# A change to a kernel

A Trainium2 kernel in raw Bass. Each change is traced through the code before it is run; then its result is given, and at the end why.

## The inputs

From the reference program:

~~~python
kernel_name = 'mk_flamingo_gated_d2_seqx_r8_6e9c35'
~~~

The reference program's inputs, by name, type and shape:

~~~text
x: float32 [8, 128, 512]
ctx_4096: float32 [8, 128, 512]
mask_BxSxS2_bk0: bool [8, 128, 128]
g_xattn: float32 [2]
g_ffn: float32 [2]
L0_ffn_A_w: float32 [512, 512]
L0_ffn_B_w: float32 [512, 512]
L0_ffn_Wq_w: float32 [16, 512]
L0_ffn_keys: float32 [64, 16]
L1_xattn_position_bias: float32 [32, 128, 128]
L1_xattn_ln_weight: float32 [512]
L1_xattn_w_q: float32 [4096, 512]
L1_xattn_w_k: float32 [4096, 512]
L1_xattn_w_v: float32 [4096, 512]
L1_xattn_w_out: float32 [512, 4096]
L1_ffn_w1: int32 [5504, 64]
L1_ffn_s1: float32 [11008]
L1_ffn_w2: int32 [5504, 64]
L1_ffn_s2: float32 [11008]
L1_ffn_w3: int32 [5504, 64]
L1_ffn_s3: float32 [11008]
~~~

## The kernel

This version passes the check below. Parts that the changes do not touch are left out, as marked.

~~~python
from contextlib import ExitStack
import concourse.bass as bass
import concourse.mybir as mybir
F32 = mybir.dt.float32
F32R = mybir.dt.float32r
I32 = mybir.dt.int32
U8 = mybir.dt.uint8
ALU = mybir.AluOpType
ACT = mybir.ActivationFunctionType
AX = mybir.AxisListType
P = 128
B = 8
D = 512
DC = D // P
T = B * P
HALF = T // 2
HB = B // 2
NE, RANK, TOPK, RD = 64, 8, 16, 16
LORA_SCALE = 32 / TOPK
HEADS, DH = 32, 128
PAIRS = HEADS // 2
HID = 1376
HC = (HID + P - 1) // P
CHUNK = 2 * DC * P + D
SHIFTS = 10
EPS = 1e-5
FAR = 1e30
LOWEST = -3.0e38
TAKEN = -1.0e38
QK0, QK1, WV, WO = range(4)
BLK = 1024
(LN1_T, SIM, CONTEXT, LN2_T, ROUTE, EXPERTS, GATED_T, MIX, LN3_T) = range(9)
ORDER = [(LN1_T, 0), (LN1_T, 1), (SIM, 0), (SIM, 1), (CONTEXT, 0), (CONTEXT, 1), (LN2_T, 0), (ROUTE, 0),
         (LN2_T, 1), (ROUTE, 1), (EXPERTS, 0), (EXPERTS, 1), (GATED_T, 0), (GATED_T, 1), (MIX, 0),
         (MIX, 1), (LN3_T, 0), (LN3_T, 1)]
def gated_layers(nc, x, ctx, ctxT, mask, small, norm_w, wq_r, keysT, ab, weights, bias, words, scales, out):
    with ExitStack() as stack:
        def sb(name, shape, dt=F32):
            return stack.enter_context(nc.sbuf_tensor(name, shape, dt))
        def sem(name):
            return stack.enter_context(nc.semaphore(name))
        psum = stack.enter_context(nc.psum_tensor("psum", [P, 8, 512], F32))
        PS = [psum[:, i, :] for i in range(8)]
        X = sb("X", [P, B, D])
        XN = sb("XN", [P, B, D])
        xT_hi = sb("xT_hi", [P, DC, T], F32R)
        xT_lo = sb("xT_lo", [P, DC, T], F32R)
# ... lines 48 to 51 left out
        R = sb("R", [P, 19456], F32R)
# ... lines 53 to 56 left out
        stat = sb("stat", [P, B, 6])
# ... lines 58 to 72 left out
        def cut(t, at, *dims):
            n = 1
            for d in dims:
                n *= d
            v = t[:, at:at + n]
            if len(dims) == 2:
                v = v.rearrange("p (a b) -> p a b", a=dims[0])
            if len(dims) == 3:
                v = v.rearrange("p (a b c) -> p a b c", a=dims[0], b=dims[1])
            return v
# ... lines 83 to 89 left out
        def ab_part(half):
            def part(c):
                at = (8192, 12288)[c // 2] + 2048 * half + 1024 * (c % 2)
                return R[:, at:at + 1024]
            return part
# ... lines 95 to 104 left out
        def unit(u):
            return u % 2, u // 2
        V_FILLS = {0: (0, 1), 2: (6, 7)}
        O_FILLS = {1: range(2, 6), 3: range(8, 12)}
        def place(i, k, first):
            if first and k < 2:
                return k
            return k - 6 if i is PAIRS else k - 4
        def fills(i, k, first):
            return i * 12 + (place(i, k, first) + 1)
        def fill_bank(i, k, first):
            return 5 + place(i, k, first) % 3
        def half(h):
            return range(HB * h, HB * h + HB)
        def hid_bank(t, m):
            return (2 * t + m + 1) % 4
        f_hi, f_lo = R[:, 8192:8192 + CHUNK], R[:, 8192 + CHUNK:8192 + 2 * CHUNK]
        h_hi, h_lo = R[:, 0:1024], R[:, 1024:2048]
        rawT, rawC = cut(RAW1, 0, DC, T), cut(RAW2, 0, B, D)
        madd = cut(RAW2, 0, B, P)
        bm = [cut(RAW2, 1024, HB, P), cut(RAW2, 1536, HB, P)]
        S2 = cut(RAW2, 2048, HB, P)
        E = cut(RAW2, 2560, HB, P)
# ... lines 128 to 130 left out
        e0, s0 = XN[:, :, 0:P], XN[:, :, P:2 * P]
        y0 = cut(RAW2, 1024, HB, D)
        hbuf = [RAW2[:, 2560:3072], RAW2[:, 0:512]]
        fw = RAW1[:, 0:CHUNK + SHIFTS].bitcast(I32)
        fs = RAW1[:, 2048:2048 + CHUNK]
        fd = RAW2[:, 1024:1024 + CHUNK]
        nw = RAW2[:, 3584:4096]
        ld_x = [sem("ld_x0"), sem("ld_x1")]
        ld_small, ld_ctxT, ld_ctx, ld_ab, ld_mask, ld_bias = (
            sem(n) for n in ("ld_small", "ld_ctxT", "ld_ctx", "ld_ab", "ld_mask", "ld_bias"))
        ld_w = [sem(f"ld_w{i}") for i in range(4)]
        ident_ready = sem("ident_ready")
        const_hi, const_hi_v, const_lo_v, const_lo = (
# ... lines 144 to 157 left out
        w_ready = [sem(f"w_ready{i}") for i in range(4)]
        qk_done, qk_hi_s, qk_lo_s = sem("qk_done"), sem("qk_hi"), sem("qk_lo")
        sc_done, bm_ready, bm_free = sem("sc_done"), sem("bm_ready"), sem("bm_free")
        bm_summed = sem("bm_summed")
        max_s, nmx_s, exp_s, rs_s, p_s = (sem(n) for n in ("max_s", "nmx_s", "exp_s", "rs_s", "p_s"))
        pt_done, pt_hi_s, pt_lo_s = sem("pt_done"), sem("pt_hi"), sem("pt_lo")
        pv_done, pv_summed = sem("pv_done"), sem("pv_summed")
        at_hi_s, at_lo_s = sem("at_hi"), sem("at_lo")
        fill_done, v_hi_s, fill_free = sem("fill_done"), sem("v_hi"), sem("fill_free")
        ld_f, deq_s, f13_hi, f13_ready, f2_hi, f2_ready = (
            sem(n) for n in ("ld_f", "deq_s", "f13_hi", "f13_ready", "f2_hi", "f2_ready"))
        ab_done, silu_s, h_s, h_hi_s, h_lo_s = (
            sem(n) for n in ("ab_done", "silu_s", "h_s", "h_hi", "h_lo"))
        o_done, o_free = sem("o_done"), sem("o_free")
        stored = sem("stored")
        def grp(stage, b):
            return 1 + HB * ORDER.index((stage, b // HB)) + b % HB
        LAST0 = grp(LN3_T, B - 1)
        def bank(g):
            return (7, 6)[(g - grp(LN3_T, HB)) % 2] if grp(LN3_T, HB) <= g <= LAST0 else g % 8
        LN4 = LAST0 + 1
        block = stack.enter_context(nc.Block())
        @block.sync
        def _(sp):
# ... lines 182 to 200 left out
            with sp.Fori(1, PAIRS) as n:
                for k in (WV, QK0, QK1, WO):
                    sp.wait_ge(const_lo, 2 + DC)
                    sp.wait_ge(w_ready[k], n)
                    sp.dma_start(RAW1[:, k * BLK:(k + 1) * BLK],
                                 weights[bass.ds(n, 1), :, k * BLK:(k + 1) * BLK]).then_inc(ld_w[k], 16)
                sp.wait_ge(mask_ready, 1)
                sp.wait_ge(bm_ready, n * 4)
                sp.dma_start(bias_t, bias[bass.ds(n, 1)]).then_inc(ld_bias, 16)
            def load_chunk(j):
                sp.dma_start(fw, words[j]).then_inc(ld_f, 16)
                sp.dma_start(fs, scales[j]).then_inc(ld_f, 16)
            for k in range(4):
                sp.wait_ge(w_ready[k], PAIRS)
            load_chunk(0)
            with sp.Fori(1, HC) as j:
                sp.wait_ge(w_ready[WO], PAIRS)
                sp.wait_ge(deq_s, j * 7)
                load_chunk(bass.ds(j, 1))
            for b in range(B):
                sp.wait_ge(o_free, 4 + B * (HC - 1) + b + 1)
                sp.dma_start(out[b], X[:, b, :]).then_inc(stored, 16)
            sp.wait_ge(stored, 16 * B)
        @block.gpsimd
        def _(pool):
            pool.memset(ident[:], 0.0).then_inc(ident_ready, 1)
            pool.memset(mhalf[:], -0.5).then_inc(ident_ready, 1)
            pool.wait_ge(ident_ready, 2)
            pool.affine_select(out=ident[:], in_=ident[:], compare_op=ALU.not_equal, fill=1.0, base=0,
                               pattern=[[-1, P]], channel_multiplier=1).then_inc(ident_ready, 1)
            def const_lows(first, chunks, hi, lo, raw):
                for c in chunks:
                    pool.wait_ge(const_hi, first + c + 1)
                    pool.tensor_tensor(lo(c), raw(c), hi(c).bitcast(F32), ALU.subtract).then_inc(const_lo, 1)
            def inverse_root(n):
                for h in range(2):
                    o = slice(HB * h, HB * h + HB)
                    pool.wait_ge(stats_ready, 2 * n - 1 + h)
                    pool.tensor_tensor(rstd[:, o], vareps[:, o], mhalf[:, o], ALU.pow).then_inc(rstd_ready, 1)
            inverse_root(1)
            const_lows(2, (2, 3), lambda c: c_hi[:, 2 * c:2 * c + 2, :], lambda c: c_lo[:, 2 * c:2 * c + 2, :],
# ... lines 242 to 244 left out
            def weight_lo(k, n):
                pool.wait_ge(w_hi_s[k], n + 1)
                pool.tensor_tensor(w_lo[k], RAW1[:, k * BLK:(k + 1) * BLK], w_hi[k].bitcast(F32),
                                   ALU.subtract).then_inc(w_ready[k], 1)
            weight_lo(WV, 0)
            weight_lo(QK0, 0)
            for h in range(2):
                o = slice(HB * h, HB * h + HB)
                pool.wait_ge(stats_ready, 5 + h)
                pool.tensor_tensor(rstd[:, o], vareps[:, o], mhalf[:, o], ALU.pow).then_inc(rstd_ready, 1)
                pool.wait_ge(rms_in, 1 + h)
                pool.tensor_tensor(rms[:, o], vareps[:, o], mhalf[:, o], ALU.pow).then_inc(rms_ready, 1)
            pool.wait_ge(mask_ready, 1)
            pool.wait_ge(filled, grp(LN3_T, HB - 1) + 1)
            pool.sem_inc(bm_free, 2)
            def pair(i, more):
                pool.wait_ge(ld_bias, i * 16 + 16)
                for u in range(4):
                    h, t = unit(u)
                    pool.wait_ge(bm_free, i * 4 + (u + 1))
                    pool.tensor_tensor(bm[u % 2], madd[:, HB * t:HB * t + HB, :],
                                       bias_t[:, h:h + 1, :].broadcast_to([P, HB, P]),
                                       ALU.add).then_inc(bm_ready, 1)
                    if u == 0:
                        weight_lo(QK1, i)
                weight_lo(WO, i)
                if more:
                    weight_lo(QK0, i + 1)
                    weight_lo(WV, i + 1)
            with pool.Fori(0, PAIRS - 1) as i:
                pair(i, True)
            pair(PAIRS - 1, False)
            def lows(n):
                pool.wait_ge(f13_hi, n + 1)
                pool.tensor_tensor(f_lo[:, 0:2 * DC * P], fd[:, 0:2 * DC * P],
                                   f_hi[:, 0:2 * DC * P].bitcast(F32), ALU.subtract).then_inc(f13_ready, 1)
                pool.wait_ge(f2_hi, n + 1)
                pool.tensor_tensor(f_lo[:, 2 * DC * P:CHUNK], fd[:, 2 * DC * P:CHUNK],
                                   f_hi[:, 2 * DC * P:CHUNK].bitcast(F32), ALU.subtract).then_inc(f2_ready, 1)
            inverse_root(4)
            lows(0)
            with pool.Fori(1, HC) as j:
                lows(j)
        @block.scalar
        def _(act):
            def copy(o, i, **k):
                return act.activation(o, i, ACT.Copy, **k)
            act.wait_ge(ld_small, 48)
            act.activation(gate[:], par[:], ACT.Tanh).then_inc(gates_ready, 1)
            def normalise(n, h):
                act.wait_ge(nmr_ready, 2 * n - 1 + h)
                for b in range(HB * h, HB * h + HB):
                    act.activation(XN[:, b, :], X[:, b, :], ACT.Identity, bias=nmr[:, b:b + 1],
                                   scale=rstd[:, b:b + 1]).then_inc(xn_ready, 1)
            def hi_T(g, b, dst):
                act.wait_ge(filled, g + 1)
                copy(dst[:, :, b * P:(b + 1) * P], PS[bank(g)].rearrange("p (c t) -> p c t", c=DC)
                     ).then_inc(hi0, 1)
            act.wait_ge(filled, 1)
            normalise(1, 0)
            copy(g_hi, PS[0][:, 0:DC * NE].rearrange("p (c e) -> p c e", c=DC)).then_inc(hi0, 1)
            for b in range(HB):
                hi_T(grp(LN1_T, b), b, xT_hi)
# ... lines 308 to 316 left out
            for h in range(2):
# ... lines 318 to 321 left out
                for b in half(h):
                    act.wait_ge(rsum_ready, b + 1)
                    copy(p_hi[:, b, :], e0[:, b, :], scale=rsum[:, b:b + 1]).then_inc(p_hi0, 1)
            act.wait_ge(ld_ab, 16)
            for c in range(DC):
                copy(ab_part(0)(c), RAW1[:, c * 1024:(c + 1) * 1024]).then_inc(const_hi, 1)
            for h in range(2):
                normalise(2, h)
# ... lines 330 to 336 left out
            def weight_hi(k, n):
                act.wait_ge(ld_w[k], n * 16 + 16)
                copy(w_hi[k], RAW1[:, k * BLK:(k + 1) * BLK]).then_inc(w_hi_s[k], 1)
            weight_hi(WV, 0)
            weight_hi(QK0, 0)
            normalise(3, 0)
            for b in half(0):
                hi_T(grp(LN3_T, b), b, xT_hi)
            def pT(i, u):
                act.wait_ge(pt_done, i * 4 + u)
                copy(pT_hi, PS[2].rearrange("p (a b) -> p a b", a=HB)).then_inc(pt_hi_s, 1)
            def attended(i, u):
                h, t = unit((u - 1) % 4)
                act.wait_ge(pv_summed, i * 4 + u)
                copy(at_hi[:, h, HALF * t:HALF * t + HALF].rearrange("p (a b) -> p a b", a=HB), E
                     ).then_inc(at_hi_s, 1)
            def pair(i, first=False, last=False):
                def value(k):
                    act.wait_ge(fill_done, fills(i, k, first))
                    n = k if k < 2 else k - 4
                    copy(v_hi[:, 2 * n:2 * n + 2, :], PS[fill_bank(i, k, first)].rearrange("p (a b) -> p a b", a=2)
                         ).then_inc(v_hi_s, 1)
                if first:
                    value(V_FILLS[0][0])
                for u in range(4):
                    act.wait_ge(qk_done, i * 8 + (2 * u + 1))
                    copy(q_hi, PS[0]).then_inc(qk_hi_s, 1)
                    if u > 0 or not first:
                        pT(i, u)
                    if u == 0:
                        weight_hi(QK1, i)
                    elif u == 2:
                        weight_hi(WO, i)
                    elif u == 3 and not last:
                        weight_hi(QK0, i + 1)
                    act.wait_ge(qk_done, i * 8 + (2 * u + 2))
                    copy(k_hi, PS[1].rearrange("p (a b) -> p a b", a=HB)).then_inc(qk_hi_s, 1)
                    if first and u == 0:
                        normalise(3, 1)
                    if first and u == 1:
                        hi_T(grp(LN3_T, 4), 4, xT_hi)
                        hi_T(grp(LN3_T, 5), 5, xT_hi)
                    if u > 0 or not first:
                        attended(i, u)
                    if first and u == 1:
                        hi_T(grp(LN3_T, 6), 6, xT_hi)
                        hi_T(grp(LN3_T, 7), 7, xT_hi)
                    if u in V_FILLS and not (first and u == 0):
                        value(V_FILLS[u][0])
                    act.wait_ge(nmx_s, i * 4 + (u + 1))
                    for b in range(HB):
                        exped = act.activation(E[:, b, :], S2[:, b, :], ACT.Exp, bias=u_nmx[:, b:b + 1],
                                               accum_out=u_sum[:, b:b + 1])
                    exped.then_inc(exp_s, 1)
                    if u == 3 and not last:
                        weight_hi(WV, i + 1)
                    if u in V_FILLS:
                        value(V_FILLS[u][1])
            pair(0, first=True)
            with act.Fori(1, PAIRS - 1) as i:
                pair(i)
            pair(PAIRS - 1, last=True)
            pT(PAIRS, 0)
            attended(PAIRS, 0)
            def split_13(n):
                act.wait_ge(deq_s, n * 7 + 7)
                copy(f_hi[:, 0:2 * DC * P], fd[:, 0:2 * DC * P]).then_inc(f13_hi, 1)
            def split_2(n):
                copy(f_hi[:, 2 * DC * P:CHUNK], fd[:, 2 * DC * P:CHUNK]).then_inc(f2_hi, 1)
            for h in range(2):
                normalise(4, h)
                if h == 0:
                    split_13(0)
                    split_2(0)
                for b in range(HB * h, HB * h + HB):
                    hi_T(LN4 + b, b, xT_hi)
            act.preload_act_table(ACT.Silu)
            def chunk(j, more):
                for t in range(2):
                    act.wait_ge(ab_done, j * 4 + (2 * t + 1))
                    act.activation(hbuf[t], PS[hid_bank(t, 0)], ACT.Silu).then_inc(silu_s, 1)
                    act.wait_ge(h_s, j * 2 + (t + 1))
                    copy(h_hi[:, HALF * t:HALF * t + HALF], hbuf[t]).then_inc(h_hi_s, 1)
                if more:
                    act.wait_ge(ab_done, j * 4 + 4)
                    split_13(j + 1)
                    act.wait_ge(o_done, j * 8 + 8)
                    split_2(j + 1)
            with act.Fori(0, HC - 1) as j:
# ... lines 426 to 428 left out
        def _(dve):
            own = [0]
            def step(ins):
                own[0] += 1
                return ins.then_inc(v0, 1)
            def settle():
                dve.wait_ge(v0, own[0])
            def sub(o, a, b):
                return dve.tensor_tensor(o, a, b.bitcast(F32), ALU.subtract)
            his = [0]
            def lo_T(g, b, hi, lo):
                his[0] += 1
                dve.wait_ge(hi0, his[0])
                sub(lo[:, :, b * P:(b + 1) * P], PS[bank(g)].rearrange("p (c t) -> p c t", c=DC),
                    hi[:, :, b * P:(b + 1) * P]).then_inc(drained, 1)
            def norm_stats(h):
                o = slice(HB * h, HB * h + HB)
                for b in half(h):
                    step(dve.bn_stats(stat[:, b, :], X[:, b, :]))
                settle()
                for b in half(h):
                    step(dve.bn_aggr(mv[:, b, :], stat[:, b, :]))
                settle()
                dve.tensor_scalar(vareps[:, o], mv[:, o, 1], EPS, None, ALU.add).then_inc(stats_ready, 1)
            def norm_shift(n, h):
                o = slice(HB * h, HB * h + HB)
                dve.wait_ge(rstd_ready, 2 * n - 1 + h)
                dve.scalar_tensor_tensor(nmr[:, o], mv[:, o, 0], -1.0, rstd[:, o], ALU.mult, ALU.mult
                                         ).then_inc(nmr_ready, 1)
# ... lines 458 to 462 left out
            his[0] = 1
            sub(g_lo, PS[0][:, 0:DC * NE].rearrange("p (c e) -> p c e", c=DC), g_hi).then_inc(drained, 1)
            for b in range(B):
                lo_T(grp(LN1_T, b), b, xT_hi, xT_lo)
# ... lines 467 to 501 left out
            def add_in(g, b, k):
                dve.wait_ge(filled, g + 1)
                dve.scalar_tensor_tensor(X[:, b, :], PS[g % 8], gate[:, k:k + 1], X[:, b, :],
                                         ALU.mult, ALU.add).then_inc(drained, 1)
            def add_half_and_norm(stage, h, k, n):
                for b in half(h):
                    add_in(grp(stage, b), b, k)
                    if h == 1 and b == HB + 1:
                        norm_shift(n, 0)
                dve.wait_ge(drained, grp(stage, HB * h + HB - 1) + 1)
                norm_stats(h)
# ... lines 513 to 559 left out
            def rms_input(h):
                o = slice(HB * h, HB * h + HB)
                settle()
                step(dve.tensor_tensor(vareps[:, o], mv[:, o, 1], rstd[:, o], ALU.mult))
                settle()
                step(dve.tensor_tensor(vareps[:, o], vareps[:, o], rstd[:, o], ALU.mult))
                settle()
                dve.tensor_scalar(vareps[:, o], vareps[:, o], EPS, None, ALU.add).then_inc(rms_in, 1)
            def attention_residual(b):
                step(dve.scalar_tensor_tensor(X[:, b, :], XN[:, b, :], gate[:, 1:2], X[:, b, :],
                                              ALU.mult, ALU.add))
            def attention_input(b):
                dve.scalar_tensor_tensor(y0[:, b, :] if b < HB else XN[:, b, :], XN[:, b, :], rms[:, b:b + 1], nw,
                                         ALU.mult, ALU.mult).then_inc(y_ready, 1)
            dve.wait_ge(ld_mask, 32)
            dve.tensor_scalar(madd, mask8, -1.0, FAR, ALU.add, ALU.mult).then_inc(mask_ready, 1)
            step(dve.tensor_reduce(keep[:], mask8, AX.X, ALU.max))
            for b in half(0):
# ... lines 578 to 590 left out
            attention_input(3)
            add_in(grp(MIX, 7), 7, 2)
            dve.wait_ge(drained, grp(MIX, B - 1) + 1)
            for b in half(0):
                lo_T(grp(LN3_T, b), b, xT_hi, xT_lo)
            norm_stats(1)
            def dequantise(n):
                dve.wait_ge(ld_f, n * 32 + 32)
                W13 = slice(0, 2 * DC * P)
                w2 = fw[:, 2 * DC * P:CHUNK].rearrange("p (m r) -> p r m", r=4)
                for k in range(5):
                    part = fw[:, W13] if k == 0 else w2[:, k - 1, :]
                    s = CHUNK + 2 * k
                    dve.tensor_scalar(part, part, fw[:, s:s + 1], fw[:, s + 1:s + 2],
                                      ALU.logical_shift_left, ALU.arith_shift_right).then_inc(deq_s, 1)
                dve.wait_ge(deq_s, n * 7 + 5)
                dve.tensor_tensor(fd[:, W13], fw[:, W13], fs[:, W13], ALU.mult).then_inc(deq_s, 1)
                dve.tensor_tensor(fd[:, 2 * DC * P:CHUNK], fw[:, 2 * DC * P:CHUNK], fs[:, 2 * DC * P:CHUNK],
                                  ALU.mult).then_inc(deq_s, 1)
            def pT(i, u):
                dve.wait_ge(pt_hi_s, i * 4 + u)
                sub(pT_lo, PS[2].rearrange("p (a b) -> p a b", a=HB), pT_hi).then_inc(pt_lo_s, 1)
            def attended(i, u):
                h, t = unit((u - 1) % 4)
                at = slice(HALF * t, HALF * t + HALF)
                dve.wait_ge(pv_done, i * 4 + u)
                dve.tensor_reduce(E, sc.rearrange("p b (s q) -> p b q s", s=2), AX.X, ALU.add).then_inc(pv_summed, 1)
                dve.wait_ge(at_hi_s, i * 4 + u)
                sub(at_lo[:, h, at].rearrange("p (a b) -> p a b", a=HB), E,
                    at_hi[:, h, at].rearrange("p (a b) -> p a b", a=HB)).then_inc(at_lo_s, 1)
            def add_out(i, k, first=False):
                n = k + 2 if k < 6 else k - 8
                dve.wait_ge(fill_done, fills(i, k, first))
                dve.scalar_tensor_tensor(X[:, n, :], PS[fill_bank(i, k, first)], gate[:, 1:2], X[:, n, :],
                                         ALU.mult, ALU.add).then_inc(fill_free, 1)
            def pair(i, first=False, last=False):
                def value(k):
                    n = k if k < 2 else k - 4
                    dve.wait_ge(v_hi_s, i * 4 + (n + 1))
                    sub(v_lo[:, 2 * n:2 * n + 2, :], PS[fill_bank(i, k, first)].rearrange("p (a b) -> p a b", a=2),
                        v_hi[:, 2 * n:2 * n + 2, :]).then_inc(fill_free, 1)
                def maxima(u):
                    dve.wait_ge(sc_done, i * 4 + (u + 1))
# ... lines 634 to 641 left out
                    dve.wait_ge(max_s, i * 16 + (4 * u + 4))
                    dve.tensor_scalar(u_nmx[:], u_max[:], -1.0, None, ALU.mult).then_inc(nmx_s, 1)
                    dve.sem_inc(bm_free, 1)
                def normed(u):
                    t = unit(u)[1]
                    dve.wait_ge(exp_s, i * 4 + (u + 1))
                    dve.reciprocal(u_rs[:], u_sum[:]).then_inc(rs_s, 1)
                    dve.wait_ge(rs_s, i * 8 + (2 * u + 1))
                    dve.tensor_tensor(u_rs[:], u_rs[:], keep[:, HB * t:HB * t + HB], ALU.mult).then_inc(rs_s, 1)
                    dve.wait_ge(rs_s, i * 8 + (2 * u + 2))
                    dve.tensor_tensor(E, E, u_rs[:].rearrange("p (a o) -> p a o", o=1).broadcast_to([P, HB, P]),
                                      ALU.mult).then_inc(p_s, 1)
                if first:
                    value(V_FILLS[0][0])
                for u in range(4):
                    dve.wait_ge(qk_hi_s, i * 8 + (2 * u + 1))
                    sub(q_lo, PS[0], q_hi).then_inc(qk_lo_s, 1)
                    if first and u == 0:
                        norm_shift(3, 1)
                        rms_input(1)
                    if u > 0 or not first:
                        pT(i, u)
                    dve.wait_ge(qk_hi_s, i * 8 + (2 * u + 2))
                    sub(k_lo, PS[1].rearrange("p (a b) -> p a b", a=HB), k_hi).then_inc(qk_lo_s, 1)
                    if first and u == 1:
                        for b in (4, 5):
                            lo_T(grp(LN3_T, b), b, xT_hi, xT_lo)
                    if u > 0 or not first:
                        attended(i, u)
# ... lines 671 to 677 left out
                    if first and u == 0:
                        dve.wait_ge(xn_ready, 3 * B)
                        for b in half(1):
                            attention_residual(b)
                    for k in outs[1:2]:
                        add_out(i, k, first)
                    if u in V_FILLS and not (first and u == 0):
                        value(V_FILLS[u][0])
                    normed(u)
                    for k in outs[2:4]:
                        add_out(i, k, first)
                    if u in V_FILLS:
                        value(V_FILLS[u][1])
# ... lines 691 to 697 left out
                            attention_residual(b)
                        settle()
            pair(0, first=True)
            with dve.Fori(1, PAIRS - 1) as i:
                pair(i)
            pair(PAIRS - 1, last=True)
            pT(PAIRS, 0)
            dve.wait_ge(fill_free, 3 + 12 * PAIRS - 4)
            norm_stats(0)
            attended(PAIRS, 0)
            norm_shift(4, 0)
            dequantise(0)
            for k in O_FILLS[1]:
                add_out(PAIRS, k)
            dve.wait_ge(fill_free, 3 + 12 * PAIRS)
            norm_stats(1)
            for b in half(0):
                lo_T(LN4 + b, b, xT_hi, xT_lo)
            norm_shift(4, 1)
            for b in half(1):
                lo_T(LN4 + b, b, xT_hi, xT_lo)
            def hidden(j, t):
                dve.wait_ge(silu_s, j * 2 + (t + 1))
                dve.wait_ge(ab_done, j * 4 + (2 * t + 2))
                dve.tensor_tensor(hbuf[t], PS[hid_bank(t, 1)], hbuf[t], ALU.mult).then_inc(h_s, 1)
            def hidden_lo(j, t):
                dve.wait_ge(h_hi_s, j * 2 + (t + 1))
                at = slice(HALF * t, HALF * t + HALF)
                sub(h_lo[:, at], hbuf[t], h_hi[:, at]).then_inc(h_lo_s, 1)
            def chunk(j, more):
                if more:
                    dve.wait_ge(f13_ready, j + 1)
                    dve.wait_ge(f2_ready, j + 1)
                    dequantise(j + 1)
                hidden(j, 0)
                hidden_lo(j, 0)
                hidden(j, 1)
                hidden_lo(j, 1)
                for n in range(B):
                    dve.wait_ge(o_done, j * 8 + (n + 1))
                    dve.scalar_tensor_tensor(X[:, n, :], PS[4 + n % 4], gate[:, 3:4], X[:, n, :],
                                             ALU.mult, ALU.add).then_inc(o_free, 1)
            with dve.Fori(0, HC - 1) as j:
                chunk(j, True)
            chunk(HC - 1, False)
        @block.tensor
        def _(pe):
            def split_mm(o, wh, wl, mh, ml, first, last):
                pe.matmul(o, wh, mh, start=first, stop=False)
                pe.matmul(o, wh, ml, start=False, stop=False)
                return pe.matmul(o, wl, mh, start=False, stop=last)
            def claim(g):
                if g >= 8:
                    pe.wait_ge(drained, g - 7)
                if grp(LN3_T, HB + 2) <= g <= LAST0:
                    pe.wait_ge(drained, g - 1)
                return PS[bank(g)]
            def transpose_tile(g, b, src=XN):
                ps = claim(g)
                for c in range(DC):
                    last = pe.transpose(ps[:, c * P:(c + 1) * P], src[:, b, c * P:(c + 1) * P], ident[:])
                last.then_inc(filled, 1)
# ... lines 760 to 765 left out
            def product(g, ps, b, src_hi, src_lo, m_hi, m_lo):
                t = slice(b * P, (b + 1) * P)
                for c in range(DC):
                    last = split_mm(ps, src_hi[:, c, t], src_lo[:, c, t], m_hi(c), m_lo(c), c == 0, c == DC - 1)
                last.then_inc(filled, 1)
            def both_halves(g, ps, b, m):
                t = slice(b * P, (b + 1) * P)
                for c in range(DC):
                    pe.matmul(ps, xT_hi[:, c, t], m(c), start=c == 0, stop=False)
                    last = pe.matmul(ps, xT_lo[:, c, t], m(c), start=False, stop=c == DC - 1)
                last.then_inc(filled, 1)
# ... lines 777 to 817 left out
            def transpose_p(i, u):
                pe.wait_ge(p_s, i * 4 + u)
                for b in range(HB):
                    last = pe.transpose(PS[2][:, b * P:(b + 1) * P], E[:, b, :], ident[:])
                last.then_inc(pt_done, 1)
            def attend(i, u, first=False):
                h, t = unit((u - 1) % 4)
                v = slice(h * DH, (h + 1) * DH)
                pe.wait_ge(pt_lo_s, i * 4 + u)
                if h == 0:
                    pe.wait_ge(fill_free, 3 + fills(i, V_FILLS[2 * t][1], first))
                for b in range(HB):
                    n = HB * t + b
                    pe.matmul(sc[:, b, :], v_hi[:, n, v], pp[:, b, :], start=True, stop=False)
                    last = pe.matmul(sc[:, b, :], v_lo[:, n, v], pp[:, b, :], start=False, stop=True)
                last.then_inc(pv_done, 1)
            def output_tile(i, k, h, first=False):
                n = k + 2 if k < 6 else k - 8
                if h == 0:
                    pe.wait_ge(fill_free, fills(i, k, first))
                t = slice(n * P, (n + 1) * P)
                w = slice(h * D, (h + 1) * D)
                last = split_mm(PS[fill_bank(i, k, first)], at_hi[:, h, t], at_lo[:, h, t], w_hi[WO][:, w],
                                w_lo[WO][:, w], h == 0, h == 1)
                if h == 1:
                    last.then_inc(fill_done, 1)
            def pair(i, first=False):
                def project(u, s):
                    h, half_ = unit(u)
                    hi, lo = (xT_hi, xT_lo) if s == 0 else (cT_hi, cT_lo)
                    t = slice(HALF * half_, HALF * half_ + HALF)
                    for c in range(DC):
                        w = slice((s * DC + c) * P, (s * DC + c + 1) * P)
                        last = split_mm(PS[s], w_hi[h][:, w], w_lo[h][:, w], hi[:, c, t], lo[:, c, t],
                                        c == 0, c == DC - 1)
                    last.then_inc(qk_done, 1)
                def value(k, part):
                    a, cs = part // 2, range(DC // 2 * (part % 2), DC // 2 * (part % 2 + 1))
                    n = 2 * (k if k < 2 else k - 4) + a
                    if part == 0:
                        pe.wait_ge(fill_free, fills(i, k, first))
                    t = slice(n * P, (n + 1) * P)
                    for c in cs:
                        w = slice(c * 256, (c + 1) * 256)
                        last = split_mm(PS[fill_bank(i, k, first)][:, a * 256:(a + 1) * 256], cT_hi[:, c, t],
                                        cT_lo[:, c, t], w_hi[WV][:, w], w_lo[WV][:, w], c == 0, c == DC - 1)
                    if part == 3:
                        last.then_inc(fill_done, 1)
                def scores(u):
                    pe.wait_ge(qk_lo_s, i * 8 + (2 * u + 2))
                    if u > 0 or not first:
                        pe.wait_ge(pv_summed, i * 4 + u)
                    for b in range(HB):
                        t = slice(b * P, (b + 1) * P)
                        pe.matmul(sc[:, b, :], q_hi[:, t], kk[:, b, :], start=True, stop=False)
                        last = pe.matmul(sc[:, b, :], q_lo[:, t], kk[:, b, :], start=False, stop=True)
                    last.then_inc(sc_done, 1)
                def input_tile(b):
                    pe.wait_ge(y_ready, b + 1)
                    transpose_tile(grp(LN3_T, b), b)
                def row_fills(u, eighth):
                    if u in V_FILLS:
                        value(V_FILLS[u][eighth // 4], eighth % 4)
                    elif u == 3 or not first:
                        output_tile(i, O_FILLS[u][eighth // 2], eighth % 2, first)
# ... lines 883 to 887 left out
                for u in range(4):
# ... lines 889 to 896 left out
                    if first and u == 1:
                        pe.wait_ge(fill_free, 3 + fills(i, V_FILLS[0][1], first))
                        input_tile(4)
                        input_tile(5)
# ... lines 901 to 905 left out
                    if u == 0:
                        pe.wait_ge(w_ready[WV], i + 1)
                    if u == 1 and not first:
                        pe.wait_ge(at_lo_s, i * 4)
                    if u == 3:
                        pe.wait_ge(w_ready[WO], i + 1)
                        pe.wait_ge(at_lo_s, i * 4 + 2)
                    start, cut_at = (4, 6) if first and u == 0 else (0, 3)
                    for eighth in range(start, cut_at):
                        row_fills(u, eighth)
                    scores(u)
                    for eighth in range(cut_at, 8):
                        row_fills(u, eighth)
            pair(0, first=True)
            with pe.Fori(1, PAIRS) as i:
                pair(i)
            transpose_p(PAIRS, 0)
            attend(PAIRS, 0)
            pe.wait_ge(at_lo_s, 4 * PAIRS)
            for k in O_FILLS[1]:
                output_tile(PAIRS, k, 0)
                output_tile(PAIRS, k, 1)
            pe.wait_ge(fill_free, 3 + 12 * PAIRS)
            for b in half(0):
                pe.wait_ge(xn_ready, 3 * B + b + 1)
                transpose_tile(LN4 + b, b)
            pe.wait_ge(drained, LN4 + HB)
            pe.sem_inc(o_free, 4)
            def hidden(j, t):
                at = slice(HALF * t, HALF * t + HALF)
                for m in range(2):
                    for c in range(DC):
                        w = slice((m * DC + c) * P, (m * DC + c + 1) * P)
                        last = split_mm(PS[hid_bank(t, m)], f_hi[:, w], f_lo[:, w], xT_hi[:, c, at],
                                        xT_lo[:, c, at], c == 0, c == DC - 1)
                    last.then_inc(ab_done, 1)
            def out(j):
                pe.wait_ge(f2_ready, j + 1)
                for n in range(B):
                    if n % HB == 0:
                        pe.wait_ge(h_lo_s, j * 2 + (n // HB + 1))
                    pe.wait_ge(o_free, j * 8 + (n + 1))
                    t = slice(n * P, (n + 1) * P)
                    w = slice(2 * DC * P, CHUNK)
                    split_mm(PS[4 + n % 4], h_hi[:, t], h_lo[:, t], f_hi[:, w], f_lo[:, w], True, True
                             ).then_inc(o_done, 1)
            pe.wait_ge(f13_ready, 1)
            hidden(0, 0)
            for b in half(1):
                pe.wait_ge(xn_ready, 3 * B + b + 1)
                transpose_tile(LN4 + b, b)
            pe.wait_ge(drained, LN4 + B)
            hidden(0, 1)
            out(0)
            with pe.Fori(1, HC) as j:
                pe.wait_ge(f13_ready, j + 1)
                hidden(j, 0)
                hidden(j, 1)
                out(j)
# ... lines 965 to 981 left out
    def spread(packed, s, rows, cols):
        n = np.arange(rows * cols).reshape(rows, cols)
        return packed[n // 128, n % 64].T, s[n // 64].T
    words = np.zeros((HC, P, CHUNK + SHIFTS), np.int32)
    scales = np.zeros((HC, P, CHUNK), np.float32)
    def hidden_chunks(m):
        m = np.pad(m, ((0, 0), (0, HC * P - HID)))
        return m.reshape(DC, P, HC, P).transpose(2, 1, 0, 3).reshape(HC, P, DC * P)
    for at, n in ((0, "1"), (DC * P, "3")):
# ... lines 991 to 1009 left out
def kernel(**inputs):
    import numpy as np
    from concourse import bacc
    from concourse.bass_utils import run_bass_kernel_spmd
    arrays = _layouts(np, {k: np.asarray(v) for k, v in inputs.items()})
    nc = bacc.Bacc("TRN2", target_bir_lowering=False, num_devices=1)
    aps = {k: nc.dram_tensor(f"in_{k}", v.shape, mybir.dt.from_np(v.dtype), kind="ExternalInput").ap()
           for k, v in arrays.items()}
    out = nc.dram_tensor("out_x", (B, P, D), F32, kind="ExternalOutput").ap()
    gated_layers(nc, out=out, **aps)
    result = run_bass_kernel_spmd(nc, [{f"in_{k}": v for k, v in arrays.items()}], core_ids=[0])
    return result.results[0]["out_x"]
~~~

## The check

Each version is built for the chip and then run in the instruction-level simulator with its race detector on. The run must end, and the outputs must be finite and agree with the reference within bounds. A version can fail by a data race, a semaphore race, a deadlock, NaN or inf, wrong values, a read of memory that it has not written, or a refusal by the build. The simulator fills memory that was never written with NaN and refuses most reads of bytes that still belong to an earlier tile.

## Change 1, to the kernel above

~~~diff
--- before.py
+++ after.py
@@ -113,11 +113,18 @@
         def fills(i, k, first):
             return i * 12 + (place(i, k, first) + 1)
         def fill_bank(i, k, first):
-            return 5 + place(i, k, first) % 3
+            return 0 if i is PAIRS and k == 5 else 5 + place(i, k, first) % 3
         def half(h):
             return range(HB * h, HB * h + HB)
         def hid_bank(t, m):
             return (2 * t + m + 1) % 4
+        H_PARTS = {0: (0,), 1: (1, 2)}
+        def h_cols(q):
+            return slice(0, HALF) if q == 0 else slice(HALF + (q - 1) * HALF // 2, HALF + q * HALF // 2)
+        def in_half(q):
+            return slice(0, HALF) if q == 0 else slice((q - 1) * HALF // 2, q * HALF // 2)
+        def h_part(q):
+            return hbuf[min(q, 1)][:, in_half(q)]
         f_hi, f_lo = R[:, 8192:8192 + CHUNK], R[:, 8192 + CHUNK:8192 + 2 * CHUNK]
         h_hi, h_lo = R[:, 0:1024], R[:, 1024:2048]
         rawT, rawC = cut(RAW1, 0, DC, T), cut(RAW2, 0, B, D)
@@ -134,6 +141,7 @@
         fw = RAW1[:, 0:CHUNK + SHIFTS].bitcast(I32)
         fs = RAW1[:, 2048:2048 + CHUNK]
         fd = RAW2[:, 1024:1024 + CHUNK]
+        fd0 = XN[:, HB:B, :].rearrange("p b d -> p (b d)")[:, 0:CHUNK]
         nw = RAW2[:, 3584:4096]
         ld_x = [sem("ld_x0"), sem("ld_x1")]
         ld_small, ld_ctxT, ld_ctx, ld_ab, ld_mask, ld_bias = (
@@ -164,8 +172,8 @@
         pv_done, pv_summed = sem("pv_done"), sem("pv_summed")
         at_hi_s, at_lo_s = sem("at_hi"), sem("at_lo")
         fill_done, v_hi_s, fill_free = sem("fill_done"), sem("v_hi"), sem("fill_free")
-        ld_f, deq_s, f13_hi, f13_ready, f2_hi, f2_ready = (
-            sem(n) for n in ("ld_f", "deq_s", "f13_hi", "f13_ready", "f2_hi", "f2_ready"))
+        ld_words, ld_scales, deq_s, f13_hi, f13_ready, f2_hi, f2_ready = (
+            sem(n) for n in ("ld_words", "ld_scales", "deq_s", "f13_hi", "f13_ready", "f2_hi", "f2_ready"))
         ab_done, silu_s, h_s, h_hi_s, h_lo_s = (
             sem(n) for n in ("ab_done", "silu_s", "h_s", "h_hi", "h_lo"))
         o_done, o_free = sem("o_done"), sem("o_free")
@@ -207,16 +215,17 @@
                 sp.wait_ge(mask_ready, 1)
                 sp.wait_ge(bm_ready, n * 4)
                 sp.dma_start(bias_t, bias[bass.ds(n, 1)]).then_inc(ld_bias, 16)
-            def load_chunk(j):
-                sp.dma_start(fw, words[j]).then_inc(ld_f, 16)
-                sp.dma_start(fs, scales[j]).then_inc(ld_f, 16)
-            for k in range(4):
+            for k in (QK0, QK1):
                 sp.wait_ge(w_ready[k], PAIRS)
-            load_chunk(0)
+            sp.dma_start(fw, words[0]).then_inc(ld_words, 16)
+            for k in (WV, WO):
+                sp.wait_ge(w_ready[k], PAIRS)
+            sp.dma_start(fs, scales[0]).then_inc(ld_scales, 16)
             with sp.Fori(1, HC) as j:
                 sp.wait_ge(w_ready[WO], PAIRS)
                 sp.wait_ge(deq_s, j * 7)
-                load_chunk(bass.ds(j, 1))
+                sp.dma_start(fw, words[bass.ds(j, 1)]).then_inc(ld_words, 16)
+                sp.dma_start(fs, scales[bass.ds(j, 1)]).then_inc(ld_scales, 16)
             for b in range(B):
                 sp.wait_ge(o_free, 4 + B * (HC - 1) + b + 1)
                 sp.dma_start(out[b], X[:, b, :]).then_inc(stored, 16)
@@ -274,15 +283,19 @@
             with pool.Fori(0, PAIRS - 1) as i:
                 pair(i, True)
             pair(PAIRS - 1, False)
-            def lows(n):
+            pool.wait_ge(ld_scales, 16)
+            pool.wait_ge(deq_s, 5)
+            for part in (slice(0, 2 * DC * P), slice(2 * DC * P, CHUNK)):
+                pool.tensor_tensor(fd0[:, part], fw[:, part], fs[:, part], ALU.mult).then_inc(deq_s, 1)
+            def lows(n, fd=fd):
                 pool.wait_ge(f13_hi, n + 1)
                 pool.tensor_tensor(f_lo[:, 0:2 * DC * P], fd[:, 0:2 * DC * P],
                                    f_hi[:, 0:2 * DC * P].bitcast(F32), ALU.subtract).then_inc(f13_ready, 1)
                 pool.wait_ge(f2_hi, n + 1)
                 pool.tensor_tensor(f_lo[:, 2 * DC * P:CHUNK], fd[:, 2 * DC * P:CHUNK],
                                    f_hi[:, 2 * DC * P:CHUNK].bitcast(F32), ALU.subtract).then_inc(f2_ready, 1)
+            lows(0, fd0)
             inverse_root(4)
-            lows(0)
             with pool.Fori(1, HC) as j:
                 lows(j)
         @block.scalar
@@ -342,6 +355,11 @@
             normalise(3, 0)
             for b in half(0):
                 hi_T(grp(LN3_T, b), b, xT_hi)
+            def split_13(n, fd=fd):
+                act.wait_ge(deq_s, n * 7 + 7)
+                copy(f_hi[:, 0:2 * DC * P], fd[:, 0:2 * DC * P]).then_inc(f13_hi, 1)
+            def split_2(n, fd=fd):
+                copy(f_hi[:, 2 * DC * P:CHUNK], fd[:, 2 * DC * P:CHUNK]).then_inc(f2_hi, 1)
             def pT(i, u):
                 act.wait_ge(pt_done, i * 4 + u)
                 copy(pT_hi, PS[2].rearrange("p (a b) -> p a b", a=HB)).then_inc(pt_hi_s, 1)
@@ -383,12 +401,16 @@
                         hi_T(grp(LN3_T, 7), 7, xT_hi)
                     if u in V_FILLS and not (first and u == 0):
                         value(V_FILLS[u][0])
+                    if u == 3 and last:
+                        split_13(0, fd0)
                     act.wait_ge(nmx_s, i * 4 + (u + 1))
                     for b in range(HB):
                         exped = act.activation(E[:, b, :], S2[:, b, :], ACT.Exp, bias=u_nmx[:, b:b + 1],
                                                accum_out=u_sum[:, b:b + 1])
                     exped.then_inc(exp_s, 1)
-                    if u == 3 and not last:
+                    if u == 3 and last:
+                        split_2(0, fd0)
+                    elif u == 3:
                         weight_hi(WV, i + 1)
                     if u in V_FILLS:
                         value(V_FILLS[u][1])
@@ -398,25 +420,20 @@
             pair(PAIRS - 1, last=True)
             pT(PAIRS, 0)
             attended(PAIRS, 0)
-            def split_13(n):
-                act.wait_ge(deq_s, n * 7 + 7)
-                copy(f_hi[:, 0:2 * DC * P], fd[:, 0:2 * DC * P]).then_inc(f13_hi, 1)
-            def split_2(n):
-                copy(f_hi[:, 2 * DC * P:CHUNK], fd[:, 2 * DC * P:CHUNK]).then_inc(f2_hi, 1)
-            for h in range(2):
-                normalise(4, h)
-                if h == 0:
-                    split_13(0)
-                    split_2(0)
-                for b in range(HB * h, HB * h + HB):
-                    hi_T(LN4 + b, b, xT_hi)
+            normalise(4, 0)
+            for b in half(0):
+                hi_T(LN4 + b, b, xT_hi)
+            normalise(4, 1)
+            for b in half(1):
+                hi_T(LN4 + b, b, xT_hi)
             act.preload_act_table(ACT.Silu)
             def chunk(j, more):
                 for t in range(2):
                     act.wait_ge(ab_done, j * 4 + (2 * t + 1))
                     act.activation(hbuf[t], PS[hid_bank(t, 0)], ACT.Silu).then_inc(silu_s, 1)
-                    act.wait_ge(h_s, j * 2 + (t + 1))
-                    copy(h_hi[:, HALF * t:HALF * t + HALF], hbuf[t]).then_inc(h_hi_s, 1)
+                    for q in H_PARTS[t]:
+                        act.wait_ge(h_s, j * 3 + (q + 1))
+                        copy(h_hi[:, h_cols(q)], h_part(q)).then_inc(h_hi_s, 1)
                 if more:
                     act.wait_ge(ab_done, j * 4 + 4)
                     split_13(j + 1)
@@ -441,10 +458,14 @@
                 dve.wait_ge(hi0, his[0])
                 sub(lo[:, :, b * P:(b + 1) * P], PS[bank(g)].rearrange("p (c t) -> p c t", c=DC),
                     hi[:, :, b * P:(b + 1) * P]).then_inc(drained, 1)
+            def tile_stats(b):
+                step(dve.bn_stats(stat[:, b, :], X[:, b, :]))
             def norm_stats(h):
+                for b in half(h):
+                    tile_stats(b)
+                half_stats(h)
+            def half_stats(h):
                 o = slice(HB * h, HB * h + HB)
-                for b in half(h):
-                    step(dve.bn_stats(stat[:, b, :], X[:, b, :]))
                 settle()
                 for b in half(h):
                     step(dve.bn_aggr(mv[:, b, :], stat[:, b, :]))
@@ -594,19 +615,20 @@
             for b in half(0):
                 lo_T(grp(LN3_T, b), b, xT_hi, xT_lo)
             norm_stats(1)
-            def dequantise(n):
-                dve.wait_ge(ld_f, n * 32 + 32)
-                W13 = slice(0, 2 * DC * P)
+            def nibbles(n):
+                dve.wait_ge(ld_words, n * 16 + 16)
                 w2 = fw[:, 2 * DC * P:CHUNK].rearrange("p (m r) -> p r m", r=4)
                 for k in range(5):
-                    part = fw[:, W13] if k == 0 else w2[:, k - 1, :]
+                    part = fw[:, 0:2 * DC * P] if k == 0 else w2[:, k - 1, :]
                     s = CHUNK + 2 * k
                     dve.tensor_scalar(part, part, fw[:, s:s + 1], fw[:, s + 1:s + 2],
                                       ALU.logical_shift_left, ALU.arith_shift_right).then_inc(deq_s, 1)
+            def dequantise(n):
+                nibbles(n)
+                dve.wait_ge(ld_scales, n * 16 + 16)
                 dve.wait_ge(deq_s, n * 7 + 5)
-                dve.tensor_tensor(fd[:, W13], fw[:, W13], fs[:, W13], ALU.mult).then_inc(deq_s, 1)
-                dve.tensor_tensor(fd[:, 2 * DC * P:CHUNK], fw[:, 2 * DC * P:CHUNK], fs[:, 2 * DC * P:CHUNK],
-                                  ALU.mult).then_inc(deq_s, 1)
+                for part in (slice(0, 2 * DC * P), slice(2 * DC * P, CHUNK)):
+                    dve.tensor_tensor(fd[:, part], fw[:, part], fs[:, part], ALU.mult).then_inc(deq_s, 1)
             def pT(i, u):
                 dve.wait_ge(pt_hi_s, i * 4 + u)
                 sub(pT_lo, PS[2].rearrange("p (a b) -> p a b", a=HB), pT_hi).then_inc(pt_lo_s, 1)
@@ -623,6 +645,9 @@
                 dve.wait_ge(fill_done, fills(i, k, first))
                 dve.scalar_tensor_tensor(X[:, n, :], PS[fill_bank(i, k, first)], gate[:, 1:2], X[:, n, :],
                                          ALU.mult, ALU.add).then_inc(fill_free, 1)
+            def added_stats(k, i=PAIRS - 1):
+                dve.wait_ge(fill_free, 3 + fills(i, k, False))
+                tile_stats(k + 2 if k < 6 else k - 8)
             def pair(i, first=False, last=False):
                 def value(k):
                     n = k if k < 2 else k - 4
@@ -661,6 +686,8 @@
                         rms_input(1)
                     if u > 0 or not first:
                         pT(i, u)
+                    if u == 2 and last:
+                        nibbles(0)
                     dve.wait_ge(qk_hi_s, i * 8 + (2 * u + 2))
                     sub(k_lo, PS[1].rearrange("p (a b) -> p a b", a=HB), k_hi).then_inc(qk_lo_s, 1)
                     if first and u == 1:
@@ -681,6 +708,9 @@
                             attention_residual(b)
                     for k in outs[1:2]:
                         add_out(i, k, first)
+                    if u == 3 and last:
+                        added_stats(8)
+                        added_stats(9)
                     if u in V_FILLS and not (first and u == 0):
                         value(V_FILLS[u][0])
                     normed(u)
@@ -701,29 +731,34 @@
             with dve.Fori(1, PAIRS - 1) as i:
                 pair(i)
             pair(PAIRS - 1, last=True)
+            added_stats(10)
             pT(PAIRS, 0)
-            dve.wait_ge(fill_free, 3 + 12 * PAIRS - 4)
-            norm_stats(0)
+            added_stats(11)
+            half_stats(0)
             attended(PAIRS, 0)
             norm_shift(4, 0)
-            dequantise(0)
-            for k in O_FILLS[1]:
+            for k in (2, 3):
                 add_out(PAIRS, k)
-            dve.wait_ge(fill_free, 3 + 12 * PAIRS)
-            norm_stats(1)
-            for b in half(0):
-                lo_T(LN4 + b, b, xT_hi, xT_lo)
+                added_stats(k, PAIRS)
+            for k in (4, 5):
+                for b in (2 * k - 8, 2 * k - 7):
+                    lo_T(LN4 + b, b, xT_hi, xT_lo)
+                add_out(PAIRS, k)
+                added_stats(k, PAIRS)
+            half_stats(1)
             norm_shift(4, 1)
             for b in half(1):
                 lo_T(LN4 + b, b, xT_hi, xT_lo)
             def hidden(j, t):
                 dve.wait_ge(silu_s, j * 2 + (t + 1))
                 dve.wait_ge(ab_done, j * 4 + (2 * t + 2))
-                dve.tensor_tensor(hbuf[t], PS[hid_bank(t, 1)], hbuf[t], ALU.mult).then_inc(h_s, 1)
+                for q in H_PARTS[t]:
+                    dve.tensor_tensor(h_part(q), PS[hid_bank(t, 1)][:, in_half(q)], h_part(q), ALU.mult
+                                      ).then_inc(h_s, 1)
             def hidden_lo(j, t):
-                dve.wait_ge(h_hi_s, j * 2 + (t + 1))
-                at = slice(HALF * t, HALF * t + HALF)
-                sub(h_lo[:, at], hbuf[t], h_hi[:, at]).then_inc(h_lo_s, 1)
+                for q in H_PARTS[t]:
+                    dve.wait_ge(h_hi_s, j * 3 + (q + 1))
+                    sub(h_lo[:, h_cols(q)], h_part(q), h_hi[:, h_cols(q)]).then_inc(h_lo_s, 1)
             def chunk(j, more):
                 if more:
                     dve.wait_ge(f13_ready, j + 1)
@@ -919,18 +954,21 @@
             pair(0, first=True)
             with pe.Fori(1, PAIRS) as i:
                 pair(i)
+            output_tile(PAIRS, 2, 0)
+            output_tile(PAIRS, 3, 0)
             transpose_p(PAIRS, 0)
+            output_tile(PAIRS, 4, 0)
+            output_tile(PAIRS, 5, 0)
             attend(PAIRS, 0)
             pe.wait_ge(at_lo_s, 4 * PAIRS)
-            for k in O_FILLS[1]:
-                output_tile(PAIRS, k, 0)
-                output_tile(PAIRS, k, 1)
-            pe.wait_ge(fill_free, 3 + 12 * PAIRS)
+            output_tile(PAIRS, 2, 1)
+            output_tile(PAIRS, 3, 1)
             for b in half(0):
                 pe.wait_ge(xn_ready, 3 * B + b + 1)
                 transpose_tile(LN4 + b, b)
+            output_tile(PAIRS, 4, 1)
+            output_tile(PAIRS, 5, 1)
             pe.wait_ge(drained, LN4 + HB)
-            pe.sem_inc(o_free, 4)
             def hidden(j, t):
                 at = slice(HALF * t, HALF * t + HALF)
                 for m in range(2):
@@ -942,8 +980,8 @@
             def out(j):
                 pe.wait_ge(f2_ready, j + 1)
                 for n in range(B):
-                    if n % HB == 0:
-                        pe.wait_ge(h_lo_s, j * 2 + (n // HB + 1))
+                    if n in (0, 4, 6):
+                        pe.wait_ge(h_lo_s, j * 3 + (0, 4, 6).index(n) + 1)
                     pe.wait_ge(o_free, j * 8 + (n + 1))
                     t = slice(n * P, (n + 1) * P)
                     w = slice(2 * DC * P, CHUNK)
@@ -951,10 +989,12 @@
                              ).then_inc(o_done, 1)
             pe.wait_ge(f13_ready, 1)
             hidden(0, 0)
+            pe.wait_ge(fill_free, 3 + 12 * PAIRS)
             for b in half(1):
                 pe.wait_ge(xn_ready, 3 * B + b + 1)
                 transpose_tile(LN4 + b, b)
             pe.wait_ge(drained, LN4 + B)
+            pe.sem_inc(o_free, 4)
             hidden(0, 1)
             out(0)
             with pe.Fori(1, HC) as j:
~~~

### Trace

1. The hunks in order.
 - Helpers: `fill_bank` returns bank 0 for `i is PAIRS and k == 5`. `H_PARTS`, `h_cols`, `in_half` and `h_part` cut the hidden columns into 512, 256 and 256.
 - `fd0` is added over XN[:, 4:8].
 - `ld_f` becomes `ld_words` and `ld_scales`.
 - SP: `fw` loads after QK0 and QK1, `fs` after WV and WO.
 - Pool: the chunk 0 multiplies go into `fd0`, and `lows(0, fd0)` moves before `inverse_root(4)`.
 - ACT: `split_13` and `split_2` of chunk 0 move into u == 3 of the last pair; the tail and the `h_hi` copies are re-cut.
 - DVE: `tile_stats`, `half_stats`, `nibbles` and `added_stats` are new. `nibbles(0)` runs at u == 2, and the tail is interleaved.
 - PE: output tiles 2 to 5 of PAIRS are split around the transposes, `attend` and the LN4 tiles. `h_lo_s` waits become three per chunk, and `sem_inc(o_free, 4)` moves later.

2. Loads. CHUNK = 2·4·128 + 512 = 1536. `fw` is RAW1 columns 0 to 1545, inside the QK0 and QK1 blocks (0 to 2047). `fs` is 2048 to 3583, inside WV and WO. Does a raw weight still have a reader? `w_ready[k]` reaches 16 only after Pool's subtract, which itself waited on ACT's copy through `w_hi_s`. Both readers are finished. In the SP loop, `deq_s >= 7j` covers all readers of `fw` and `fs`, so each load semaphore has one DMA in flight.

3. `deq_s`. For chunk 0, DVE adds 5 and Pool adds 2 after `pool.wait_ge(deq_s, 5)`. Can chunk 1 increments fill the count? `nibbles(1)` waits `ld_words >= 32`, and that load waits `deq_s >= 7`. They cannot. For later chunks DVE gives all seven, and the wait for 7n+5 meets its own five shifts.

4. Progress into the last pair. `nibbles(0)` needs `w_ready[QK1]` = 16, given after Pool's u == 0 work of pair 15. Pool's multiplies come after bm for u = 3, which needs `bm_free >= 64`: 2 initial plus 62 maxima, so the maxima of u = 1. It also needs `weight_lo(WO, 15)`, fed by ACT at u == 2. ACT's `split_13(0, fd0)` at u == 3 therefore waits on nothing behind itself. No cycle here.

5. `fd0` bytes. XN[:, 4:7] was last read for the input tiles and residuals of pair 0. Its next writer is `normalise(4, 1)`, behind `nmr_ready`, then `rstd_ready`, which Pool's `inverse_root(4)` gives after `lows(0, fd0)`. The Trainium skill warns that successive Pool instructions do not synchronise the Q7 cores. Here, though, each core works through its own partitions in turn, and the later instruction completes only once all cores have finished it, so the earlier reads are over. The operands are SBUF on Pool, no PSUM, and the multiply writes every byte before the copies read.

6. `f_hi` and `f_lo` are R columns 8192 to 11263, now written while pair 15 is finishing. The printed part does not say which of the weights, v, q/k or p tiles lie there, since that layout is left out. At the write ACT has waited `qk_done >= 128`, so all projections are complete. If v were there, its reads by `attend` would still be due. This stays open and is not counted as a fault.

7. PE tail, fill numbering. `place(PAIRS, k) = k - 6` gives -4, -3, -2, -1 for k = 2 to 5. `fills` is 16·12 + place + 1, so 189, 190, 191, 192. Banks are 5 + place % 3 = 7, 5, 6, and for k = 5 now 0. Are the four banks distinct? They are, so opening four groups together clears no other group's bits. Bank 0 was last used by the u = 3 projection, and `transpose_p(PAIRS, 0)` waits `p_s >= 64`, which DVE gives after reading PS[0] for `q_lo`. Bank 0 is free at that point.

8. The counts behind those fills. Pair 0 makes fills 1 to 8 (k = 0, 1, then 6 to 11). Pairs 1 to 15 make 12 each, so 188 are made before the tail. Every fill gives one `fill_free`. With the offset 3 that appears in `3 + 12 * PAIRS` and `3 + fills(...)`, freed fill n corresponds to `fill_free = n + 3`. The initial increments are in a left-out part. The passing kernel's DVE wait for 195 before `norm_stats(1)` fits a total of 192 + 3.

9. Now the waits of the new order. `output_tile` is not edited: `if h == 0: pe.wait_ge(fill_free, fills(i, k, first))`.
 - k = 2 needs 189, so fill 186 freed: pair 15, met.
 - k = 3 needs 190, fill 187: met.
 - k = 4 needs 191, fill 188: met by the last `add_out` of pair 15.
 - k = 5 needs 192, so fill 189 freed. Fill 189 is k = 2 of this same tail.

10. Who gives the 192nd increment? Only DVE's `add_out(PAIRS, 2)`, which first waits `fill_done >= 189`. `fill_done` is incremented under `if h == 1`, that is by `output_tile(PAIRS, 2, 1)`. In the new PE order that call stands after `output_tile(PAIRS, 5, 0)`, `attend(PAIRS, 0)` and `pe.wait_ge(at_lo_s, 4 * PAIRS)`. PE runs its stream in order, so it stands at the wait for 192 while `fill_free` is at most 3 + 188 = 191.

11. Can DVE get there another way? Its order is `pT(PAIRS, 0)`, `added_stats(11)` (needs 191, met), `half_stats(0)`, then `attended(PAIRS, 0)` with `pv_done >= 64`. That increment comes from `attend(PAIRS, 0)`, also behind the stuck PE wait. DVE stops even before `add_out`. In the old order k = 2 and 3 were each completed before k = 5 opened, so 192 was reachable. The bank of k = 5 was moved to 0, but its count still asks for a drain of the bank 7 tile.

12. Remaining places. `h_s`, `h_hi_s` and `h_lo_s` all use 3 per chunk, with q columns 0:512, 512:768 and 768:1024; PE waits at n = 0, 4 and 6 match them. `lo_T` keeps its order 0 to 7. The later `o_free` increment precedes `hidden(0, 1)` and `out(0)`, so it starves no wait. The first three chunk stages look consistent, but are not reached.

13. Weighing. The unprinted R layout leaves a possible race at the early `f_hi` write. The wait in step 9 fails on every schedule: PE needs increment 192, which hangs on an instruction later in PE's own stream. The forecast is a hang after the last pair, with PE at k = 5, DVE at `pv_done`, and ACT behind it in `attended(PAIRS, 0)`.

Verdict before the run: it deadlocks (chance of passing: 4 in 100).

### Result

The version was refused by the build.

~~~text
AssertionError: tensor_tensor on nc.gpsimd: mult with in0 dt.int32, in1 dt.float32 and out dt.float32 has no Pool-engine datapath: with a floating-point out the Pool engine runs only pow, or add, subtract and mult on floating-point inputs (neuron-cc: NCC_IBIR766 "the Pool engine only supports pow/add/subtract/mult for float TensorTensor", or NCC_IXCG966 / NCC_IXCG083 when in0 is a 32- or 64-bit integer); use nc.vector.tensor_tensor
  line 1059, in kernel: gated_layers(nc, out=out, **aps)
  line 233, in gated_layers: @block.gpsimd
  line 289, in _: pool.tensor_tensor(fd0[:, part], fw[:, part], fs[:, part], ALU.mult).then_inc(deq_s, 1)
~~~

## Trying a fix

The message names `pool.tensor_tensor(fd0[:, part], fw[:, part], fs[:, part], ALU.mult)`, line 289. `fw` is `RAW1` bitcast to `I32`, while `fs` and `fd0` are float32; with a floating-point out, a Pool `tensor_tensor` multiply is refused when in0 is a 32- or 64-bit integer, and `fw` is in0 here. The change set this off by moving chunk 0's two multiplies from DVE to Pool. Chunk 0 must still reach `fd0`, with `deq_s` at 7, before ACT's `split_13(0, fd0)`. DVE already runs this mixed multiply for every later chunk, so it can do so at `u == 3` of the last pair. A Pool cast before the multiply would add a pass. The refusal also hid the fault of steps 9 to 11: tile 5 now uses bank 0 but still waits for 192. It needs only tile 4's count, 191, since `p_s >= 64` frees bank 0.

~~~diff
--- before.py
+++ after.py
@@ -284,8 +284,4 @@
                 pair(i, True)
             pair(PAIRS - 1, False)
-            pool.wait_ge(ld_scales, 16)
-            pool.wait_ge(deq_s, 5)
-            for part in (slice(0, 2 * DC * P), slice(2 * DC * P, CHUNK)):
-                pool.tensor_tensor(fd0[:, part], fw[:, part], fs[:, part], ALU.mult).then_inc(deq_s, 1)
             def lows(n, fd=fd):
                 pool.wait_ge(f13_hi, n + 1)
@@ -626,4 +622,6 @@
             def dequantise(n):
                 nibbles(n)
+                scaled(n)
+            def scaled(n, fd=fd):
                 dve.wait_ge(ld_scales, n * 16 + 16)
                 dve.wait_ge(deq_s, n * 7 + 5)
@@ -689,4 +687,6 @@
                     if u == 2 and last:
                         nibbles(0)
+                    if u == 3 and last:
+                        scaled(0, fd0)
                     dve.wait_ge(qk_hi_s, i * 8 + (2 * u + 2))
                     sub(k_lo, PS[1].rearrange("p (a b) -> p a b", a=HB), k_hi).then_inc(qk_lo_s, 1)
@@ -870,5 +870,5 @@
                 n = k + 2 if k < 6 else k - 8
                 if h == 0:
-                    pe.wait_ge(fill_free, fills(i, k, first))
+                    pe.wait_ge(fill_free, fills(i, k - 1 if i is PAIRS and k == 5 else k, first))
                 t = slice(n * P, (n + 1) * P)
                 w = slice(h * D, (h + 1) * D)
~~~

DVE gives all seven `deq_s` increments. Its wait on `ld_scales` at `u == 3` needs `w_ready[WO]` at 16, fed by ACT at `u == 2` and by maxima through `u == 1`, so no cycle forms. PE reaches `attend(PAIRS, 0)` with 191, and DVE's later adds give 192 to 195. The remaining risk is the layout left out: early `f_hi` and `f_lo` writes may meet live tiles, or `XN[:, 4:8]` may have an unseen reader. The counts otherwise favour a pass. Chance of passing: 80 in 100.

The patched version passed the check.

The run confirms that the version with both mends builds, ends and agrees with the reference; it was not run on a chip. The patch cures the refusal but gives up the move of chunk 0's multiplies to Pool: Vector issues both inside the last pair, and Pool keeps the subtracts of `lows`. That the early `f_hi` and `f_lo` writes meet no live tile rests on this run alone, since the layout of `R` is in left-out lines. The `fill_free` hunk was not tested alone, so the hang is not proven by a run. "It needs only tile 4's count, 191" is too strong: bank 0 needs no fill count, and PE has already met 191.

## Why change 1 failed

The deciding rule comes from the message: a Pool `tensor_tensor` multiply with a floating-point out is refused when in0 is a 32- or 64-bit integer. Before the change, the mixed multiply stood in `dequantise` as `dve.tensor_tensor`. The Pool subtracts in `lows` read float32 on both sides, since `f_hi` is bitcast to F32. For the second fault, an in-order engine may not wait for a count whose increment depends on a later instruction of its own stream.

On a chip. The build refuses this version, so no program exists and nothing reaches a chip.

The trace in hindsight. Step 5 went wrong. It closed the new multiply with "The operands are SBUF on Pool, no PSUM", checking memory but never element types. The printed `.bitcast(I32)` on `fw`, beside the F32 `fs`, showed a mixed-type multiply newly placed on Pool. Step 13 then ranked a hang first, although a build refusal comes before any run.

Steps 9 to 11 hold by the printed code if `fill_free` starts with three increments; those are in left-out lines and are inferred from the offset 3 in the waits. That hang was never run, because the build refused the version first. The patched version asks for tile 4's count instead.

To carry over. When an elementwise instruction moves from Vector to Pool, follow each operand name back to its `bitcast` and compare all element types with what the builder allows on Pool for that operation. Do this before tracing semaphores, since a refusal by the build comes ahead of any hang.
